# Grouped-query self-attention, cross-attention and routed LoRA feed-forward on 1024 tokens

A Trainium2 kernel in raw Bass, and a series of changes to it. Each change is traced through the code, then its result is given.

The kernel handles 1024 tokens as eight tiles of 128 and gives each engine its own instruction stream, ordered against the others only by explicit semaphores. A first part runs the grouped-query attention in phases that overlap projection, rotary embedding, softmax and output projection through the eight PSUM banks of `ps`. The cross-attention then turns normalised tiles with `turn_x`, projects queries, keys and values in units that use banks 0 to 2 through `proj2_bank`, and computes scores in groups of four banks with `scores2`. ScalarE copies each result out of PSUM and counts it in `proj2_copied`, `scores2_copied` or `x_t_ready`, and TensorE waits on these counts, or on `bias_seeded`, before it reuses a bank. The value tiles start from their bias, which a ones-by-`bias_v` matmul writes for the first three tiles and `seed_bias` for the rest; a routed LoRA feed-forward follows.

## The inputs

The reference program's inputs, by name, type and shape:

~~~text
x: float32 [8, 128, 512]
ctx_4096: float32 [8, 128, 512]
L0_attn_scales_q: float32 [4, 4096]
L0_attn_scales_k: float32 [4, 1024]
L0_attn_scales_v: float32 [4, 1024]
L0_attn_scales_o: float32 [32, 512]
L0_attn_qw_q: int32 [512, 4096]
L0_attn_qw_k: int32 [512, 1024]
L0_attn_qw_v: int32 [512, 1024]
L0_attn_qw_o: int32 [4096, 512]
L0_xattn_Wq: float32 [512, 512]
L0_xattn_bq: float32 [512]
L0_xattn_Wk: float32 [512, 512]
L0_xattn_bk: float32 [512]
L0_xattn_Wv: float32 [512, 512]
L0_xattn_bv: float32 [512]
L0_ffn_weight: float32 [512, 512]
L0_ffn_lora_A: float32 [8, 512, 16]
L0_ffn_lora_B: float32 [8, 16, 512]
L0_ffn_gw1: float32 [32, 512]
L0_ffn_gb1: float32 [32]
L0_ffn_ln_gamma: float32 [32]
L0_ffn_ln_beta: float32 [32]
L0_ffn_gw2: float32 [8, 32]
L0_ffn_gb2: float32 [8]
~~~

## The kernel

This version passes the check below. Parts that the changes do not touch are left out, as marked.

~~~python
from contextlib import ExitStack
import numpy as np
import concourse.bass as bass
from concourse import mybir
F32 = mybir.dt.float32
F32R = mybir.dt.float32r
BF16 = mybir.dt.bfloat16
I32 = mybir.dt.int32
U32 = mybir.dt.uint32
ALU = mybir.AluOpType
ACT = mybir.ActivationFunctionType
AX = mybir.AxisListType
P = 128
NB = 8
T = NB * P
D = 512
KC = D // P
NKV = 8
QPK = 4
NT = 2 + QPK
HALF = T // 2
BPH = NB // 2
ZERO = 8.0
SCALE = 1.0 / float(np.sqrt(P))
NEG = -3.0e38
XH = 16
XD = D // XH
XSCALE = 1.0 / float(np.sqrt(XD))
E = 8
R = 16
ER = E * R
GH = 4 * E
CAPACITY = float(int(3.0 * T / E))
ALPHA = 1.0 / R
EPS = 1e-5
LN_GROUPS = [[(0, 2), (2, 2), (4, 2), (6, 2)], [(0, 2), (2, 2), (4, 2), (6, 2)], [(0, 2), (2, 2), (4, 2), (6, 2)]]
K2_TILES = (1, 2, 3, 4)
UNITS = 24
SLOT = [4, 5, 6, 7, 0, 1, 2, 3]
APART = 5
ROPE_TILES = [0, 2, 3, 4, 5]
ARENA = 32768
HEADS_AT = 20480
OUTS = QPK * KC
RING = 3
LAST = 2 * NKV - 1
PRODUCTS = (
    "G0 G1 G2 O0 G3 G4 G5 G6 O1 G7 G8 G9 G10 G11 O2 O3 O4 O5 G12 O6 O7 O8 G13 G14 G15 O9 G16 G17 G18 G19 G20 "
    "G21 O10 O11 G22 G23 O12 O13 O14 O15").split()
FIRST_SUMS = "0.1 0.2 1.1 0.3 1.2 2.1 1.3 2.2 3.1 2.3 3.2 4.1 3.3 4.2 5.1 4.3 5.2 5.3".split()
TURNS = "V T0 T1 T2 T3".split()
def wait(eng, sem, value):
    if isinstance(value, int) and value <= 0:
        return
    eng.wait_ge(sem, value)
def build(nc, t, out):
    with ExitStack() as ctx:
        def sb(name, shape, dt=F32):
            return ctx.enter_context(nc.sbuf_tensor(name, shape, dt))
        def sem(name):
            return ctx.enter_context(nc.semaphore(name))
        with ExitStack() as first:
            x_hi = first.enter_context(nc.sbuf_tensor("x_hi", [P, KC, T], F32R))
            x_lo = first.enter_context(nc.sbuf_tensor("x_lo", [P, KC, T], F32R))
        late = sb("late", [P, 2 * KC * T])
        with ExitStack() as first:
            w_sb = first.enter_context(nc.sbuf_tensor("w_sb", [P, NT, KC, P], F32R))
# ... lines 68 to 75 left out
        with ExitStack() as first:
            first.enter_context(nc.sbuf_tensor("before_heads", [P, HEADS_AT], F32))
            heads_hi = first.enter_context(nc.sbuf_tensor("heads_hi", [P, 2, QPK, HALF], F32R))
            heads_lo = first.enter_context(nc.sbuf_tensor("heads_lo", [P, 2, QPK, HALF], F32R))
# ... lines 80 to 108 left out
        def scale_of(j, c, g):
            return scales[:, bass.ds((NT * KC) * j + (KC * c + g), 1)]
        def out_scale_of(j, u):
            return out_scales[:, bass.ds(OUTS * j + u, 1)]
        def y_of(half, nt):
            return y[:, half * BPH:(half + 1) * BPH, nt * P:(nt + 1) * P]
        mask = consts[:, 1, :]
        def cos_of(c):
            return consts[:, 2 if c == 0 else 4, :]
        def sin_of(c):
            return consts[:, 3 if c == 0 else 5, :]
        def by_tile(v):
            return v.rearrange("p (b q) -> p b q", q=P)
        def every_tile(v):
            return v.unsqueeze(1).broadcast_to([P, BPH, P])
# ... lines 124 to 149 left out
        def carve_late(*shape):
            n = int(np.prod(shape))
            v = late[:, late_at[0]:late_at[0] + n]
            late_at[0] += n
            return v.rearrange("p (a b) -> p a b", b=shape[1]) if len(shape) == 2 else v
# ... lines 155 to 186 left out
        bias_qk = sb("bias_qk", [P, 2 * KC])
        ones = sb("ones", [P, P])
        minus_half = sb("minus_half", [P, NB])
        stats = sb("stats", [P, NB, 6])
# ... lines 191 to 193 left out
        ps = ctx.enter_context(nc.psum_tensor("ps", [P, 8, 512], F32))
        banks = [ps[:, i, :] for i in range(8)]
        product_ps = [banks[0], banks[1], banks[2], banks[7]]
        first_ps = [0, 1, 2, 7, 3, 4, 6]
        score_ps = banks[3:5]
        turn_ps = banks[5]
        pv_ps = banks[6]
        consts_in = sem("consts_in")
        x_in = [[sem(f"x_{half}_{g}_in") for g in range(KC)] for half in range(2)]
# ... lines 203 to 246 left out
        v2_in = sem("v2_in")
        params_in = sem("params_in")
        experts_in = sem("experts_in")
        ones_ready = sem("ones_ready")
# ... lines 251 to 257 left out
        proj2_done = sem("proj2_done")
        proj2_copied = sem("proj2_copied")
        scored2 = sem("scored2")
        scores2_copied = sem("scores2_copied")
        shifted2 = sem("shifted2")
        apart2_ready = sem("apart2_ready")
        factor2_ready = sem("factor2_ready")
        soft_step = sem("soft_step")
        bias_seeded = sem("bias_seeded")
        exp2_done = sem("exp2_done")
        weights2_ready = sem("weights2_ready")
# ... lines 269 to 292 left out
        GROUPS = NT * KC
        RT = len(ROPE_TILES)
        DVE_TILES = KC - 1
        def out_by_act(u):
            return u % KC == KC - 1
        def dve_index(u):
            return DVE_TILES * (u // KC) + u % KC
        def wait_out_read(eng, p, u):
            if out_by_act(u):
                wait(eng, out_scaled, KC * p + u // KC + 1)
            else:
                wait(eng, out_added, DVE_TILES * QPK * p + dve_index(u) + 1)
        def scaled_count(p, c, g):
            if p == 0:
                return FIRST_SUMS.index(f"{c}.{g}") + 1
            return (GROUPS - NT) * p + (KC - 1) * c + g
        def summed_count(p, c):
            return scaled_count(p, c, KC - 1)
        def product_bank(name):
            return product_ps[PRODUCTS.index(name) % 4]
        def group_bank(p, u):
            if p == 0:
                return banks[first_ps[u % len(first_ps)]]
            return product_bank(f"G{u}")
        def raw_of(p, c):
            return raw_first[:, c, :] if p == 0 else raw[:, c % RING, :]
        def wait_group_read(eng, p, u):
            if u % KC == 0:
                wait(eng, act_scaled, NT * p + u // KC + 1)
            else:
                wait(eng, dve_scaled, scaled_count(p, u // KC, u % KC))
        def out_bank(p, u):
            return product_bank(f"O{u}")
# ... lines 326 to 337 left out
        def wait_product_bank(f, name):
# ... lines 339 to 344 left out
            while body >= 0:
# ... lines 346 to 352 left out
                if kind == "G" and body == LAST and u // KC in K2_TILES and u % KC == 0:
                    wait(nc.tensor, proj2_copied, K2_TILES.index(u // KC) + 1)
                    return
                if kind == "O" and body >= 1:
# ... lines 357 to 361 left out
        def att_bank(b):
            return banks[6 if b % 2 == 0 else 4]
        def turn_y_bank(b):
            return banks[3 + b % 2] if b < BPH else banks[3]
        def turn2_bank(layer, b):
            if layer == 1:
                return banks[5]
            return banks[5 + b % 2] if b < BPH else banks[3]
        def proj2_bank(i):
            if i < BPH:
                return product_bank(f"G{KC * K2_TILES[i]}")
            return banks[i % 3]
        def rope_index(p, c):
            return RT * (p - 1) + ROPE_TILES.index(c)
# ... lines 376 to 387 left out
        def _(sp):
            def load_x(half, g):
                sp.dma_start(x_stage[:, g, half * HALF:(half + 1) * HALF],
                             t["x_t"][:, g, half * HALF:(half + 1) * HALF]).then_inc(x_in[half][g], 16)
            def load_first_w(c):
                sp.dma_start(w_int[:, c], t["qkv"][0][:, c]).then_inc(w_first_in[c], 16)
# ... lines 394 to 403 left out
            def load_wo_piece(j, k):
                if k == 0:
                    wait(sp, wo_ready, QPK * j)
                if k < QPK:
                    sp.dma_start(wo_int[:, k, :], t["o"][j][:, k, :]).then_inc(wo_in, 16)
            def load_w_pieces(j, tiles):
                if 0 in tiles:
                    wait(sp, w_ready, NT * j)
                for c in tiles:
                    sp.dma_start(w_int[:, c], t["qkv"][j][:, c]).then_inc(w_in, 16)
# ... lines 414 to 420 left out
            def turn_first(c):
                wait(sp, dve_scaled, summed_count(0, c))
                i = ROPE_TILES.index(c)
                for a, b in ((0, 64), (64, 0)):
                    sp.dma_start(turned_first[a:a + 64, i, :], raw_first[b:b + 64, c, :]).then_inc(first_turned_in[i], 16)
# ... lines 426 to 433 left out
            sp.dma_start(out_scales[:, :], t["o_scales"]).then_inc(out_scales_in, 16)
            sp.dma_start(bias_qk[:, :], t["bias_qk"]).then_inc(params_in, 16)
            sp.dma_start(gw2_t[:, :], t["gw2_t"]).then_inc(params_in, 16)
            sp.dma_start(params[:, :], t["params"].partition_broadcast(P)).then_inc(params_in, 16)
            W_PIECES = [(0, 1), (2,), (3,), (4,), (5,)]
            def first_phase(j):
                for k, c in enumerate(ROPE_TILES):
                    turn(2 * j + 1, c)
                    if j == 0 and k < BPH:
                        sp.dma_start(y[:, 2 * k:2 * k + 2, :], t["x"][:, 2 * k:2 * k + 2, :]).then_inc(y_in, 16)
# ... lines 444 to 459 left out
            sp.wait_ge(group_done, GROUPS * 2 * NKV)
            sp.dma_start(bias_v, t["bias_v"].partition_broadcast(P)).then_inc(params_in, 16)
            sp.wait_ge(out_done, OUTS * 2 * NKV)
            sp.dma_start(wv2[:, :, :], t["wv2"]).then_inc(v2_in, 16)
# ... lines 464 to 472 left out
        def _(pool):
            def convert(c):
                nc.gpsimd.tensor_scalar(w_sb[:, c], w_int[:, c], -ZERO, 1.0, ALU.add, ALU.mult).then_inc(w_ready, 1)
# ... lines 476 to 482 left out
            def times_sin(p, c):
                i = rope_index(p, c)
                wait(pool, turned_in[i % 2], 32 * (i // 2 + 1))
                nc.gpsimd.tensor_tensor(by_tile(turned[:, i % 2, :]), by_tile(turned[:, i % 2, :]), every_tile(sin_of(c)),
                                        ALU.mult).then_inc(sin_done, 1)
            def rotate(p, c):
# ... lines 489 to 492 left out
                half = p % 2
                dst = (k_t if c == 0 else q_t[:, c - 2, :])[:, half * HALF:(half + 1) * HALF]
                nc.gpsimd.tensor_tensor(dst, raw_cos[:, i % 2, :], turned[:, i % 2, :], ALU.add).then_inc(rotated, 1)
            def add_part(p, u):
# ... lines 497 to 504 left out
                def cosine(c):
                    if project:
                        times_cos(f + 1, c)
                def sine(c):
                    if project:
                        times_sin(f + 1, c)
                def total(c):
                    if project:
                        rotate(f + 1, c)
# ... lines 514 to 518 left out
                def outs(*products):
                    if f > 0:
                        for u in products:
                            add_part(f - 1, u)
# ... lines 523 to 548 left out
            def first_cos(c):
                i = ROPE_TILES.index(c)
                wait(pool, dve_scaled, summed_count(0, c))
                nc.gpsimd.tensor_tensor(by_tile(cos_first[:, i, :]), by_tile(raw_first[:, c, :]),
                                        every_tile(cos_of(c)), ALU.mult).then_inc(first_cos_done[i], 1)
            def first_sin(c):
                i = ROPE_TILES.index(c)
                wait(pool, first_turned_in[i], 32)
                nc.gpsimd.tensor_tensor(by_tile(turned_first[:, i, :]), by_tile(turned_first[:, i, :]),
                                        every_tile(sin_of(c)), ALU.mult).then_inc(first_sin_done[i], 1)
            def first_total(c):
                i = ROPE_TILES.index(c)
                wait(pool, first_cos_done[i], 1)
                wait(pool, first_sin_done[i], 1)
                dst = (k_t if c == 0 else q_t[:, c - 2, :])[:, 0:HALF]
                nc.gpsimd.tensor_tensor(dst, cos_first[:, i, :], turned_first[:, i, :], ALU.add).then_inc(rotated, 1)
            first_cos(0)
# ... lines 566 to 576 left out
            nc.gpsimd.memset(minus_half[:, :], -0.5).then_inc(ones_ready, 1)
            nc.gpsimd.memset(ones[:, :], 1.0).then_inc(ones_ready, 1)
            pool.wait_ge(ones_ready, 2)
            groups = 0
# ... lines 581 to 604 left out
        def _(act):
            def cut_x(half, g):
                act.wait_ge(x_in[half][g], 16)
                nc.scalar.activation(x_hi[:, g, half * HALF:(half + 1) * HALF],
                                     x_stage[:, g, half * HALF:(half + 1) * HALF], ACT.Copy).then_inc(x_hi_ready, 1)
            def first_weights(c):
                act.wait_ge(w_first_in[c], 16)
                nc.scalar.activation(w_sb[:, c], w_int[:, c], ACT.Copy, bias=-ZERO).then_inc(w_ready, 1)
# ... lines 613 to 617 left out
            def scale_group(p, c):
                wait(act, group_done, GROUPS * p + KC * c + 1)
                wait_ring(act, p, c)
                nc.scalar.activation(raw_of(p, c), group_bank(p, KC * c), ACT.Copy,
                                     scale=scale_of(p // 2, c, 0)).then_inc(act_scaled, 1)
# ... lines 623 to 667 left out
            def copy_k2(i):
                n, half = i % KC, i // (2 * KC)
                act.wait_ge(proj2_done, i + 1)
                nc.scalar.activation(k2_t[:, n, half * HALF:(half + 1) * HALF], proj2_bank(i), ACT.Identity,
                                     bias=bias_qk[:, 4 + n:5 + n]).then_inc(proj2_copied, 1)
            def convert_wo(j, h):
                wait(act, wo_in, 16 * QPK * (j + 1))
                wait(act, out_done, OUTS * (2 * j - 1) + KC * (h + 1))
                nc.scalar.activation(wo_sb[:, h, :], wo_int[:, h, :], ACT.Copy, bias=-ZERO).then_inc(wo_ready, 1)
# ... lines 677 to 683 left out
                def exp(s):
                    if f >= 0:
                        exps(n + s)
                def seed(s):
                    if f >= 0 and n + s < NB * NKV:
                        seed_mask(n + s)
                def norm(s):
                    if f >= 0:
                        normalise(n + s)
                def copy_turned(s):
                    if f >= 0:
                        copy_probs(n + s)
                def copy_head(s):
                    if f >= 0:
                        copy_heads(n + s)
                def copy_values():
                    if f < LAST:
                        copy_v(f + 1)
                def outs(u):
                    if f > 0:
                        scale_out(f - 1, u)
                def weights(h):
                    if f >= 0 and f % 2 == 0:
                        convert_wo(f // 2, h)
# ... lines 708 to 739 left out
                outs(15)
                weights(3)
                copy_head(3)
            first_weights(1)
            scale_group(0, 0)
            first_weights(2)
            scale_group(0, 1)
            act.wait_ge(consts_in, 16)
            nc.scalar.activation(ident_b[:, :], ident, ACT.Copy).then_inc(mask_ready, 1)
            first_weights(3)
            scale_group(0, 2)
            first_weights(4)
            scale_group(0, 3)
            first_weights(5)
            copy_v(0)
            scale_group(0, 4)
            cut_x(1, 0)
            cut_x(1, 1)
            scale_group(0, 5)
            cut_x(1, 2)
            cut_x(1, 3)
            nc.scalar.activation(mask_b[:, :, :], mask.unsqueeze(1).broadcast_to([P, QPK, P]), ACT.Copy).then_inc(mask_ready, 1)
            phase(0)
            act.wait_ge(out_scales_in, 16)
            for f in range(1, LAST):
                phase(f)
            act.wait_ge(params_in, 48)
            phase(LAST)
            def copy_y(b):
                act.wait_ge(y_turned, b + 1)
                nc.scalar.activation(y[:, b, :], turn_y_bank(b), ACT.Copy).then_inc(y_ready, 1)
            def copy_x_t(layer, b, dst):
                act.wait_ge(x_turned, layer * NB + b + 1)
                nc.scalar.activation(dst[:, :, b * P:(b + 1) * P],
                                     turn2_bank(layer, b).rearrange("p (c q) -> p c q", c=KC), ACT.Copy).then_inc(x_t_ready, 1)
            def copy_q2(i):
                n, half = i % KC, i // (2 * KC + KC)
                act.wait_ge(proj2_done, i + 1)
                nc.scalar.activation(q2_t[:, n, half * HALF:(half + 1) * HALF], proj2_bank(i), ACT.Identity,
                                     bias=bias_qk[:, n:n + 1]).then_inc(proj2_copied, 1)
            def copy_scores2(b):
                act.wait_ge(scored2, b + 1)
                nc.scalar.activation(xs[:, SLOT[b], :], ps[:, 4 * (b % 2):4 * (b % 2) + 4, :].rearrange("p a n -> p (a n)"),
                                     ACT.Copy).then_inc(scores2_copied, 1)
            def exps2(b):
                act.wait_ge(shifted2, b + 1)
                nc.scalar.activation(xs[:, SLOT[b], :], xs[:, SLOT[b], :], ACT.Exp, scale=XSCALE).then_inc(exp2_done, 1)
            def seed_bias(b):
                i = 4 * KC + b
                wait(act, proj2_copied, i - 2)
                nc.scalar.activation(proj2_bank(i), bias_v, ACT.Copy).then_inc(bias_seeded, 1)
            def copy_v2(b):
                i = 4 * KC + b
                act.wait_ge(proj2_done, i + 1)
                nc.scalar.activation(v2[:, b, :], proj2_bank(i), ACT.Copy).then_inc(proj2_copied, 1)
            copy_y(0)
            copy_y(1)
            scale_out(LAST, 3)
            copy_y(2)
            copy_y(3)
            scale_out(LAST, 7)
            scale_out(LAST, 11)
            copy_x_t(0, 0, x2_t)
            copy_x_t(0, 1, x2_t)
            scale_out(LAST, 15)
            copy_x_t(0, 2, x2_t)
            copy_x_t(0, 3, x2_t)
            wait(act, part_added, QPK * 2 * NKV)
            for n in range(KC):
                copy_y(BPH + n)
                copy_q2(KC + n)
            for b in range(BPH):
                copy_scores2(b)
            act.wait_ge(params_in, 64)
            for b in range(BPH):
                copy_x_t(0, BPH + b, x2_t)
                copy_k2(2 * KC + b)
                if b > 1:
                    exps2(b - 2)
            copy_q2(12)
            exps2(2)
            copy_q2(13)
            exps2(3)
            copy_q2(14)
            copy_q2(15)
            for b in range(BPH):
                copy_scores2(BPH + b)
            copy_v2(0)
            seed_bias(3)
            act.wait_ge(apart2_ready, 1)
            nc.scalar.activation(x_c, x_c, ACT.Exp, scale=XSCALE).then_inc(factor2_ready, 1)
            exps2(4)
            copy_v2(1)
            seed_bias(4)
            exps2(5)
            exps2(6)
            copy_v2(2)
            seed_bias(5)
            exps2(7)
            for b in range(3, NB):
                copy_v2(b)
                if b + 3 < NB:
                    seed_bias(b + 3)
            def copy_att(b):
                act.wait_ge(pv2_done, b + 1)
                wait(act, att_turned, b - 1)
                nc.scalar.activation(att_t[:, b % 2, :], att_bank(b), ACT.Copy).then_inc(att_copied, 1)
            for b in range(5):
                copy_att(b)
            copy_x_t(1, 0, x3_t)
            copy_x_t(1, 1, x3_t)
            copy_att(5)
            copy_att(6)
            copy_x_t(1, 2, x3_t)
            copy_x_t(1, 3, x3_t)
            copy_att(7)
            for b in range(4, NB):
                copy_x_t(1, b, x3_t)
            for k in range(2):
                act.wait_ge(hid_turned, 1)
                nc.scalar.activation(hid_t[0:GH, k * 512:(k + 1) * 512], banks[6 + k][0:GH, :], ACT.Copy).then_inc(hid_t_ready, 1)
            act.wait_ge(diff_ready, 1)
            nc.scalar.activation(g_e2, g_diff, ACT.Exp).then_inc(e2_ready, 1)
            for k in range(2):
                act.wait_ge(tmp_turned, 1)
                nc.scalar.activation(tmp_t[:, k * 512:(k + 1) * 512], banks[6 + k], ACT.Copy).then_inc(tmp_t_ready, 1)
        @block.vector
        def _(dve):
            def cut_x(half, g):
                part = slice(half * HALF, (half + 1) * HALF)
                dve.wait_ge(x_hi_ready, KC * half + g + 1)
                nc.vector.tensor_tensor(x_lo[:, g, part], x_stage[:, g, part], x_hi[:, g, part].bitcast(F32),
                                        ALU.subtract).then_inc(x_lo_ready, 1)
            for g in range(KC):
                cut_x(0, g)
            dve.wait_ge(scales_in, 16)
            def add_group(p, c, g):
                wait(dve, group_done, GROUPS * p + KC * c + g + 1)
                if g == 1:
                    wait(dve, act_scaled, NT * p + c + 1)
                else:
                    wait(dve, dve_scaled, scaled_count(p, c, g - 1))
                acc = raw_of(p, c)
                nc.vector.scalar_tensor_tensor(acc, group_bank(p, KC * c + g), scale_of(p // 2, c, g), acc,
                                               ALU.mult, ALU.add).then_inc(dve_scaled, 1)
            def maxima(n):
                s = n % 2
                wait(dve, scored, n + 1)
                nc.vector.tensor_reduce(neg_max[:, s, :], score_ps[s][:, :].rearrange("p (h k) -> p h k", k=P),
                                        AX.X, ALU.max, negate=True).then_inc(max_done, 1)
            def inverse(n):
                s = n % 2
                wait(dve, exp_done, n + 1)
                nc.vector.reciprocal(row_inv[:, s, :], row_sum[:, s, :]).then_inc(inv_ready, 1)
# ... lines 894 to 908 left out
                def add_groups(c, *groups):
                    if f < LAST:
                        for g in groups:
                            add_group(f + 1, c, g)
                def outs(*products):
                    if f > 0:
                        for u in products:
                            add_out(f - 1, u)
                def maximum(s):
                    if f >= 0:
                        maxima(n + s)
                def inv(s):
                    if f >= 0:
                        inverse(n + s)
                def cut(s):
                    if f >= 0:
                        cut_heads(n + s)
# ... lines 926 to 957 left out
            def first_sum(name):
                add_group(0, int(name[0]), int(name[2]))
# ... lines 960 to 999 left out
            def layernorm_stats(layer, first, count, after=None, value=0):
                for b in range(first, first + count):
                    if after is not None:
                        dve.wait_ge(after, value + b + 1)
                    nc.vector.bn_stats(stats[:, b, :], y[:, b, :]).then_inc(stats_done, 1)
# ... lines 1005 to 1037 left out
            def over_groups(v):
                return v.unsqueeze(1).broadcast_to([P, 16, P])
            def by_group(v):
                return v.rearrange("p (g q) -> p g q", q=P)
            def fold(v, op, dst):
                for n in (1024, 512, 256):
                    step(nc.vector.tensor_tensor(v[:, 0:n], v[:, 0:n], v[:, n:2 * n], op))
                step(nc.vector.tensor_tensor(dst, v[:, 0:P], v[:, P:2 * P], op))
            def maximum2(h):
                first = BPH * h
                for b in range(first + 1, first + BPH):
                    dve.wait_ge(scores2_copied, b + 1)
                    step(nc.vector.tensor_tensor(x_max, xs[:, SLOT[b], :], xs[:, SLOT[first], :] if b == first + 1 else x_max,
                                                 ALU.max))
                fold(x_max, ALU.max, x_m[h])
            def shift(h):
                for b in range(BPH * h, BPH * (h + 1)):
                    nc.vector.tensor_tensor(by_group(xs[:, SLOT[b], :]), by_group(xs[:, SLOT[b], :]), over_groups(x_m[h]),
                                            ALU.subtract).then_inc(shifted2, 1)
            def add_exps(h):
                first = BPH * h
                for b in range(first + 1, first + BPH):
                    dve.wait_ge(exp2_done, b + 1)
                    step(nc.vector.tensor_tensor(x_sum, xs[:, SLOT[b], :], xs[:, SLOT[first], :] if b == first + 1 else x_sum,
                                                 ALU.add))
                fold(x_sum, ALU.add, x_s[h])
# ... lines 1064 to 1076 left out
            def weigh(b):
                nc.vector.tensor_tensor(by_group(xs[:, SLOT[b], :]), by_group(xs[:, SLOT[b], :]), over_groups(x_r[b // BPH]),
                                        ALU.mult).then_inc(weights2_ready, 1)
            def add_attended(b):
                dve.wait_ge(att_turned, b + 1)
                nc.vector.tensor_tensor(y[:, b, :].rearrange("p (d h) -> p d h", h=XH),
                                        banks[7].rearrange("p (h d) -> p d h", h=XH),
                                        y[:, b, :].rearrange("p (d h) -> p d h", h=XH), ALU.add).then_inc(attended2, 1)
            def add_main(b):
                dve.wait_ge(main_done, b + 1)
                nc.vector.tensor_tensor(y[:, b, :], banks[3 + b % 2], y[:, b, :], ALU.add).then_inc(main_added, 1)
            dve.wait_ge(normed, NB)
            weigh(0)
# ... lines 1090 to 1108 left out
            def tiles_of(v, n):
                return v.unsqueeze(1).broadcast_to([P, NB, n])
            def across(v, n):
                return v.unsqueeze(2).broadcast_to([P, NB, n])
            dve.wait_ge(params_in, 64)
            def first_products(k):
                count = min(3, NB - 3 * k)
                return ps[:, k, 0:count * (GH + ER)].rearrange("p (b c) -> p b c", b=count), slice(3 * k, 3 * k + count), count
            for k in range(3):
                products, tiles, count = first_products(k)
# ... lines 1119 to 1136 left out
            dve.wait_ge(gates_done, 1)
            then(nc.vector.tensor_tensor(gates, banks[5][:, 0:NB * E].rearrange("p (b e) -> p b e", e=E), tiles_of(gb2_b, E), ALU.add))
            for b in range(NB):
                ins = nc.vector.max(top_v[:, b, :], gates[:, b, :])
# ... lines 1141 to 1160 left out
            dve.wait_ge(counted, 1)
            then(nc.vector.tensor_scalar(allowed, banks[5][:, 64:64 + 2 * E], CAPACITY, ALPHA, ALU.is_le, ALU.mult))
            then(nc.vector.tensor_tensor(gated, gated, tiles_of(allowed, 2 * E), ALU.mult))
            then(nc.vector.tensor_tensor(w_exp, gated[:, :, 0:E], gated[:, :, E:2 * E], ALU.add))
# ... lines 1165 to 1171 left out
            for k, (first, count) in enumerate(LN_GROUPS[2]):
                for b in range(first, first + count):
                    if b < APART:
                        dve.wait_ge(lora_done, b + 1)
                        dve.wait_ge(main_added, b + 1)
                        nc.vector.tensor_tensor(y[:, b, :], banks[b % 3], y[:, b, :], ALU.add).then_inc(lora_added, 1)
                    elif b > APART:
                        add_main(b)
# ... lines 1180 to 1189 left out
        def _(pe):
# ... lines 1191 to 1203 left out
            def scores(n):
# ... lines 1205 to 1208 left out
                if n < 2:
                    nc.tensor.matmul(score_ps[s][:, :], ident_b[:, :], mask_b[:, :, :].rearrange("p h k -> p (h k)"),
                                     start=True, stop=False)
                for h in range(QPK):
                    mm = nc.tensor.matmul(score_ps[s][:, h * P:(h + 1) * P], q_t[:, h, b * P:(b + 1) * P],
                                          k_t[:, b * P:(b + 1) * P], start=False, stop=(n >= 2 or h == QPK - 1),
                                          skip_group_check=(n >= 2))
                mm.then_inc(scored, 1)
            def turn_probs(n):
# ... lines 1218 to 1229 left out
            def weigh_v(n):
# ... lines 1231 to 1235 left out
                nc.tensor.matmul(pv_ps[:, :], v_sb[:, b, :], probs_t[:, s, :, :].rearrange("p h q -> p (h q)"),
                                 start=True, stop=True).then_inc(pv_done, 1)
            def project_out(p, u):
                h, nt, half = u // KC, u % KC, p % 2
# ... lines 1240 to 1248 left out
            def channels_by_token(i, w, src):
                nt, half = i % KC, i // (2 * KC)
                for g in range(KC):
                    mm = nc.tensor.matmul(proj2_bank(i), w[:, g, nt * P:(nt + 1) * P], src[:, g, half * HALF:(half + 1) * HALF],
                                          start=(g == 0), stop=(g == KC - 1))
                mm.then_inc(proj2_done, 1)
# ... lines 1255 to 1263 left out
                def outs(*products):
                    if f > 0:
                        for u in products:
                            project_out(f - 1, u)
                def score(s):
                    if f >= 0:
                        scores(n + s)
                def turn_values():
                    if f < LAST:
                        turn_v(f + 1)
                def turn(s):
                    if f >= 0:
                        turn_probs(n + s)
                def weigh(s):
                    if f >= 0:
                        weigh_v(n + s)
# ... lines 1280 to 1310 left out
                groups(5, 2, 3)
                outs(12)
                weigh(2)
                turn(3)
                outs(13, 14, 15)
                weigh(3)
            for c in range(4):
                for g in range(KC):
                    project(0, c, g)
            pe.wait_ge(consts_in, 16)
            turn_v(0)
            for c in range(4, NT):
                for g in range(KC):
                    project(0, c, g)
            pe.wait_ge(mask_ready, 2)
            for f in range(LAST):
                phase(f)
            pe.wait_ge(k2_in, 16)
            pe.wait_ge(ctx_in, 16 * KC)
            phase(LAST)
            def turn_x(layer, b):
                pe.wait_ge(normed, layer * NB + b + 1)
                if layer == 1:
                    wait(pe, x_t_ready, NB + b)
                else:
                    wait(pe, x_t_ready, b - 1 if b < BPH else b)
                bank = turn2_bank(layer, b)
                for g in range(KC):
                    mm = nc.tensor.transpose(bank[:, g * P:(g + 1) * P], y[:, b, g * P:(g + 1) * P], ident)
                mm.then_inc(x_turned, 1)
            def turn_y(b):
                last = LAST + b // BPH
                pe.wait_ge(out_added, DVE_TILES * QPK * last)
                pe.wait_ge(part_added, QPK * last)
                wait(pe, y_ready, b - 1 if b < BPH else b)
                for nt in range(KC):
                    mm = nc.tensor.transpose(turn_y_bank(b)[:, nt * P:(nt + 1) * P], y[:, b, nt * P:(nt + 1) * P], ident)
                mm.then_inc(y_turned, 1)
            def next_unit(i, w, src):
                wait(pe, proj2_copied, i - 2)
                channels_by_token(i, w, src)
            def scores2(b):
                wait(pe, scores2_copied, b - 1)
                tokens = slice(b * P, (b + 1) * P)
                for n in range(KC):
                    for i in range(4):
                        rows = slice(XD * i, XD * i + XD)
                        mm = nc.tensor.matmul(banks[4 * (b % 2) + i][:, n * P:(n + 1) * P],
                                              k2_t[rows, n, tokens], q2_t[rows, n, tokens], start=True, stop=True)
                mm.then_inc(scored2, 1)
            def values(b):
                i = 4 * KC + b
                first = b < 3
                if first:
                    wait(pe, proj2_copied, i - 2)
                    nc.tensor.matmul(proj2_bank(i), ones[0:1, :], bias_v[0:1, :], start=True, stop=False)
                else:
                    wait(pe, bias_seeded, b - 2)
                for g in range(KC):
                    mm = nc.tensor.matmul(proj2_bank(i), ctx_t[:, g, b * P:(b + 1) * P], wv2[:, g, :],
                                          start=False, stop=not first or g == KC - 1, skip_group_check=not first)
                mm.then_inc(proj2_done, 1)
            def outs_last(*products):
                for u in products:
                    project_out(LAST, u)
            turn_y(0)
            turn_y(1)
            outs_last(0, 1, 2, 3)
            turn_y(2)
            turn_y(3)
            outs_last(4, 5, 6, 7, 8, 9, 10, 11)
            turn_x(0, 0)
            turn_x(0, 1)
            outs_last(12, 13, 14, 15)
            turn_x(0, 2)
            turn_x(0, 3)
            pe.wait_ge(q2_in, 16)
            pe.wait_ge(x_t_ready, BPH)
            pe.wait_ge(out_added, DVE_TILES * QPK * 2 * NKV)
            pe.wait_ge(part_added, QPK * 2 * NKV)
            for n in range(KC):
                turn_y(BPH + n)
                next_unit(KC + n, wq2, x2_t)
            pe.wait_ge(proj2_copied, 2 * KC)
            for b in range(BPH):
                scores2(b)
            pe.wait_ge(scores2_copied, BPH - 1)
            for b in range(BPH):
                turn_x(0, BPH + b)
                next_unit(2 * KC + b, wk2, ctx_t)
            pe.wait_ge(x_t_ready, NB)
            for n in range(KC):
                next_unit(3 * KC + n, wq2, x2_t)
            pe.wait_ge(ones_ready, 2)
            pe.wait_ge(params_in, 64)
            pe.wait_ge(v2_in, 16)
            pe.wait_ge(proj2_copied, 4 * KC)
            for b in range(BPH):
                scores2(BPH + b)
            pe.wait_ge(scores2_copied, NB - 1)
            for b in range(NB):
                values(b)
            def attend(b):
                pe.wait_ge(weights2_ready, b + 1)
                pe.wait_ge(proj2_copied, 4 * KC + b + 1)
                wait(pe, att_copied, b - 1)
                for n in range(KC):
                    for i in range(4):
                        h = 4 * n + i
                        mm = nc.tensor.matmul(att_bank(b)[32 * i:32 * i + 32, n * P:(n + 1) * P], v2[:, b, h * XD:(h + 1) * XD],
                                              xs[:, SLOT[b], (KC * i + n) * P:(KC * i + n + 1) * P], start=True, stop=True)
                mm.then_inc(pv2_done, 1)
            def turn_att(b):
                pe.wait_ge(att_copied, b + 1)
                wait(pe, attended2, b)
                for n in range(KC):
                    mm = nc.tensor.transpose(banks[7][:, n * P:(n + 1) * P], att_t[:, b % 2, n * P:(n + 1) * P], ident)
                mm.then_inc(att_turned, 1)
            def gate_and_lora(b):
                wait(pe, x_t_ready, NB + b + 1)
                for g in range(KC):
                    mm = nc.tensor.matmul(banks[b // 3][:, (b % 3) * (GH + ER):(b % 3 + 1) * (GH + ER)],
                                          x3_t[:, g, b * P:(b + 1) * P], w_ga[:, g, :], start=(g == 0), stop=(g == KC - 1))
                mm.then_inc(hidden_done, 1)
            def main(b, with_lora=False):
                wait(pe, x_t_ready, NB + b + 1)
                wait(pe, main_added, b - 1)
                for g in range(KC):
                    mm = nc.tensor.matmul(banks[3 + b % 2], x3_t[:, g, b * P:(b + 1) * P], w_main[:, g, :],
                                          start=(g == 0), stop=(g == KC - 1 and not with_lora))
                if not with_lora:
                    mm.then_inc(main_done, 1)
            def add_lora(b):
                pe.wait_ge(tmp_t_ready, b // 4 + 1)
                nc.tensor.matmul(banks[3 + b % 2], tmp_t[:, b * P:(b + 1) * P], w_b[:, :],
                                 start=False, stop=True).then_inc(main_done, 1)
            attend(0)
            attend(1)
            turn_att(0)
            attend(2)
            turn_att(1)
            attend(3)
            turn_att(2)
# ... lines 1454 to 1483 left out
            for b in range(NB):
                mm = nc.tensor.transpose(banks[6 + b // 4][0:GH, (b % 4) * P:(b % 4 + 1) * P], hid[:, b, :], ident)
            mm.then_inc(hid_turned, 1)
            main(2)
            for b in range(NB):
                if b % 4 == 0:
                    pe.wait_ge(hid_t_ready, b // 4 + 1)
                mm = nc.tensor.matmul(banks[5][:, b * E:(b + 1) * E], hid_t[0:GH, b * P:(b + 1) * P], gw2_t[:, :],
                                      start=True, stop=True)
            mm.then_inc(gates_done, 1)
            main(3)
            pe.wait_ge(onehot_ready, 2)
            for b in range(NB):
                mm = nc.tensor.matmul(banks[5][:, 64:64 + 2 * E], ones[:, :], onehot[:, b, :], start=(b == 0), stop=(b == NB - 1))
            mm.then_inc(counted, 1)
            main(4)
            main(5, with_lora=True)
            pe.wait_ge(tmp_ready, 3)
            for b in range(NB):
                mm = nc.tensor.transpose(banks[6 + b // 4][:, (b % 4) * P:(b % 4 + 1) * P], tmp[:, b, :], ident)
            mm.then_inc(tmp_turned, 1)
            def lora(b):
                pe.wait_ge(tmp_t_ready, b // 4 + 1)
                wait(pe, lora_added, b - 2)
                nc.tensor.matmul(banks[b % 3], tmp_t[:, b * P:(b + 1) * P], w_b[:, :],
                                 start=True, stop=True).then_inc(lora_done, 1)
            lora(0)
            lora(1)
            add_lora(5)
            main(6, with_lora=True)
            add_lora(6)
            lora(2)
            lora(3)
            main(7, with_lora=True)
            lora(4)
            add_lora(7)
# ... lines 1520 to 1528 left out
def lay_out(i):
    i = {k: np.asarray(v) for k, v in i.items()}
    def by_chunk(w):
        return w.reshape(-1, P, w.shape[-1]).transpose(1, 0, 2)
    def qkv(q, k, v, rows):
        q = q.reshape(rows, NKV, QPK, P).transpose(1, 2, 0, 3)
        k = k.reshape(rows, NKV, 1, P).transpose(1, 2, 0, 3)
        v = v.reshape(rows, NKV, 1, P).transpose(1, 2, 0, 3)
        return np.concatenate([k, v, q], axis=1)
# ... lines 1538 to 1552 left out
    a["bias_qk"] = np.concatenate([i["L0_xattn_bq"].reshape(KC, P).T, i["L0_xattn_bk"].reshape(KC, P).T], axis=1)
    a["bias_v"] = i["L0_xattn_bv"]
    a["w_main"] = by_chunk(i["L0_ffn_weight"].T)
    a["w_ga"] = by_chunk(np.concatenate([i["L0_ffn_gw1"].T, i["L0_ffn_lora_A"].transpose(1, 0, 2).reshape(D, ER)], axis=1))
# ... lines 1557 to 1561 left out
def kernel(**inputs):
    import concourse.bacc as _bacc
    from concourse.bass_utils import run_bass_kernel_spmd as _run
    nc = _bacc.Bacc("TRN2", target_bir_lowering=False, num_devices=1)
    arrays = {f"in_{k}": v for k, v in lay_out(inputs).items()}
    t = {k[3:]: nc.dram_tensor(k, v.shape, mybir.dt.from_np(v.dtype), kind="ExternalInput").ap() for k, v in arrays.items()}
    out = nc.dram_tensor("out", (P, NB, D), F32, kind="ExternalOutput").ap()
# ... lines 1569 to 1572 left out
~~~

## The check

Each version is built for the chip and then run in the instruction-level simulator with its race detector on. The run must end, and the outputs must be finite and agree with the reference within bounds. A version can fail by a data race (a PSUM bank conflict among them), a semaphore race, a deadlock, NaN or inf, wrong values, a read of memory that it has not written, or a refusal by the build. The simulator fills memory that was never written with NaN and refuses most reads of bytes that still belong to an earlier tile.

## Change 1, to the kernel above

This one passes the check and is taken as given; a later change starts from it.

~~~diff
--- before.py
+++ after.py
@@ -779,7 +779,7 @@
                                      bias=bias_qk[:, n:n + 1]).then_inc(proj2_copied, 1)
             def copy_scores2(b):
                 act.wait_ge(scored2, b + 1)
-                nc.scalar.activation(xs[:, SLOT[b], :], ps[:, 4 * (b % 2):4 * (b % 2) + 4, :].rearrange("p a n -> p (a n)"),
+                nc.scalar.activation(xs[:, SLOT[b], :], ps[:, 4:8, :].rearrange("p a n -> p (a n)"),
                                      ACT.Copy).then_inc(scores2_copied, 1)
             def exps2(b):
                 act.wait_ge(shifted2, b + 1)
@@ -810,36 +810,35 @@
                 copy_q2(KC + n)
             for b in range(BPH):
                 copy_scores2(b)
-            act.wait_ge(params_in, 64)
-            for b in range(BPH):
                 copy_x_t(0, BPH + b, x2_t)
                 copy_k2(2 * KC + b)
-                if b > 1:
-                    exps2(b - 2)
+            act.wait_ge(params_in, 64)
             copy_q2(12)
+            exps2(0)
+            copy_q2(13)
+            seed_bias(0)
+            exps2(1)
             exps2(2)
-            copy_q2(13)
+            copy_q2(14)
+            seed_bias(1)
             exps2(3)
-            copy_q2(14)
             copy_q2(15)
+            seed_bias(2)
             for b in range(BPH):
                 copy_scores2(BPH + b)
-            copy_v2(0)
-            seed_bias(3)
+                copy_v2(b)
+                seed_bias(b + 3)
             act.wait_ge(apart2_ready, 1)
             nc.scalar.activation(x_c, x_c, ACT.Exp, scale=XSCALE).then_inc(factor2_ready, 1)
+            copy_v2(4)
+            seed_bias(7)
             exps2(4)
-            copy_v2(1)
-            seed_bias(4)
+            copy_v2(5)
             exps2(5)
             exps2(6)
-            copy_v2(2)
-            seed_bias(5)
+            copy_v2(6)
             exps2(7)
-            for b in range(3, NB):
-                copy_v2(b)
-                if b + 3 < NB:
-                    seed_bias(b + 3)
+            copy_v2(7)
             def copy_att(b):
                 act.wait_ge(pv2_done, b + 1)
                 wait(act, att_turned, b - 1)
@@ -1350,25 +1349,20 @@
                 wait(pe, proj2_copied, i - 2)
                 channels_by_token(i, w, src)
             def scores2(b):
-                wait(pe, scores2_copied, b - 1)
+                wait(pe, scores2_copied, b)
                 tokens = slice(b * P, (b + 1) * P)
                 for n in range(KC):
                     for i in range(4):
                         rows = slice(XD * i, XD * i + XD)
-                        mm = nc.tensor.matmul(banks[4 * (b % 2) + i][:, n * P:(n + 1) * P],
+                        mm = nc.tensor.matmul(banks[4 + i][:, n * P:(n + 1) * P],
                                               k2_t[rows, n, tokens], q2_t[rows, n, tokens], start=True, stop=True)
                 mm.then_inc(scored2, 1)
             def values(b):
                 i = 4 * KC + b
-                first = b < 3
-                if first:
-                    wait(pe, proj2_copied, i - 2)
-                    nc.tensor.matmul(proj2_bank(i), ones[0:1, :], bias_v[0:1, :], start=True, stop=False)
-                else:
-                    wait(pe, bias_seeded, b - 2)
+                wait(pe, bias_seeded, b + 1)
                 for g in range(KC):
                     mm = nc.tensor.matmul(proj2_bank(i), ctx_t[:, g, b * P:(b + 1) * P], wv2[:, g, :],
-                                          start=False, stop=not first or g == KC - 1, skip_group_check=not first)
+                                          start=False, stop=True, skip_group_check=True)
                 mm.then_inc(proj2_done, 1)
             def outs_last(*products):
                 for u in products:
@@ -1394,8 +1388,6 @@
             pe.wait_ge(proj2_copied, 2 * KC)
             for b in range(BPH):
                 scores2(b)
-            pe.wait_ge(scores2_copied, BPH - 1)
-            for b in range(BPH):
                 turn_x(0, BPH + b)
                 next_unit(2 * KC + b, wk2, ctx_t)
             pe.wait_ge(x_t_ready, NB)
@@ -1407,8 +1399,8 @@
             pe.wait_ge(proj2_copied, 4 * KC)
             for b in range(BPH):
                 scores2(BPH + b)
-            pe.wait_ge(scores2_copied, NB - 1)
-            for b in range(NB):
+                values(b)
+            for b in range(BPH, NB):
                 values(b)
             def attend(b):
                 pe.wait_ge(weights2_ready, b + 1)
~~~

## Change 2, to the kernel above

~~~diff
--- before.py
+++ after.py
@@ -779,7 +779,7 @@
                                      bias=bias_qk[:, n:n + 1]).then_inc(proj2_copied, 1)
             def copy_scores2(b):
                 act.wait_ge(scored2, b + 1)
-                nc.scalar.activation(xs[:, SLOT[b], :], ps[:, 4 * (b % 2):4 * (b % 2) + 4, :].rearrange("p a n -> p (a n)"),
+                nc.scalar.activation(xs[:, SLOT[b], :], ps[:, 4:8, :].rearrange("p a n -> p (a n)"),
                                      ACT.Copy).then_inc(scores2_copied, 1)
             def exps2(b):
                 act.wait_ge(shifted2, b + 1)
~~~

copy_scores2 now reads banks 4 to 7 for every tile, while scores2 keeps alternating between the two halves of PSUM under its old wait. Two things are to be checked: whether scores2_copied orders each scores2 write to banks 4 to 7 against every copy_scores2 read of them, and whether the banks copy_scores2(b) reads hold the scores of tile b for every b.

`scores2(b)` writes `banks[4 * (b % 2) + i]`: tile 0 goes to banks 0 to 3, tile 1 to banks 4 to 7. Its `wait(pe, scores2_copied, b - 1)` has the value 0 for tile 1, and `wait` returns at once for that, so TensorE issues `scores2(1)` directly behind `scores2(0)`.

`copy_scores2(0)` waits for `scored2` to reach 1, which the last matmul of `scores2(0)` provides, and then reads `ps[:, 4:8, :]`. The sixteen matmuls of `scores2(1)` write those same four banks in that window, and only their last one brings `scored2` to 2. TensorE does not wait for this copy and the copy does not wait for `scores2(1)`, so ScalarE's read of bank 4 and TensorE's writes to it are unordered. The very first copy is a data race.

As to the contents, tiles 0, 2, 4 and 6 have their scores in banks 0 to 3, which no `copy_scores2` reads now. Their slots of `xs` receive other contents. That second fault shows only when the outputs are compared, after the race has already been met.

Verdict: it fails with a data race.

Result: the version failed with a data race.

~~~text
PsumBankConflict: PSUM bank conflict (core 0): Activation READ(ps) and the earlier PE WRITE(ps) both use PSUM bank 4, partitions 0-31, and nothing orders them: the earlier instruction is PE instruction #2027 and engine Activation is only synchronized with PE instructions through #2018. Two engines may not access one 2048-byte PSUM bank within the same 32-partition quadrant at the same time, reads included and whether or not their bytes overlap (here partitions 0-127 on PE and 0-127 on Activation): the bank is one single-ported RAM per partition and the hardware does not arbitrate. On trn2 the NEFF runs to completion and NRT reports TRAINIUM_NC_ERROR_TYPE_PSUM_COLLISION (NRT_EXEC_COMPLETED_WITH_ERR, code 1004), a colliding read can return corrupted data and a colliding Activation or DVE write is mostly dropped; measured for every pairing of a PE write, an Activation read or write and a DVE read or write in one block, clean across quadrants and across banks. Order the two with a semaphore wait, or put them on different banks. (neuron-cc's scheduler fences such pairs, in a pass concourse does not run; Tile serializes the accesses to each PSUM bank.)
[cut]
~~~

## Change 3, on top of change 1

~~~diff
--- before.py
+++ after.py
@@ -779,7 +779,7 @@
                                      bias=bias_qk[:, n:n + 1]).then_inc(proj2_copied, 1)
             def copy_scores2(b):
                 act.wait_ge(scored2, b + 1)
-                nc.scalar.activation(xs[:, SLOT[b], :], ps[:, 4:8, :].rearrange("p a n -> p (a n)"),
+                nc.scalar.activation(xs[:, SLOT[b], :], ps[:, 4 * (b % 2):4 * (b % 2) + 4, :].rearrange("p a n -> p (a n)"),
                                      ACT.Copy).then_inc(scores2_copied, 1)
             def exps2(b):
                 act.wait_ge(shifted2, b + 1)
~~~

copy_scores2 goes back to reading alternating halves of PSUM, while scores2 still writes banks 4 to 7 for every tile. Two things are to be checked: whether copy_scores2(b) reads the banks that scores2(b) filled for even b as well as odd, and whether banks 0 to 3 are free of unordered writes from turn_x, next_unit and values whenever copy_scores2 reads them.

`scores2(b)` writes `banks[4 + i]`, as in the version it starts from. `copy_scores2(b)` reads banks 4 to 7 for odd b, but for even b the slice `4 * (b % 2):4 * (b % 2) + 4` is banks 0 to 3. Four tiles are thus copied from banks without their scores, a fault of values that shows only in the comparison after the run.

Behind `scores2(0)` TensorE runs `turn_x(0, 4)` into bank 3 and `next_unit(8, wk2, ctx_t)` into `banks[8 % 3]`, bank 2. The unit's wait is `proj2_copied` at 6, reached by `copy_q2(5)`, which stands ahead of `copy_scores2(0)` on ScalarE. `turn_x(0, 4)` waits on `normed` and on `x_t_ready` at 4, the latter also reached ahead of that copy. The wait for `scores2_copied` at 1 is in `scores2(1)`, behind unit 8.

`copy_scores2(0)` needs only `scored2` at 1, which precedes unit 8. Its read of bank 2 and the unit's write there are unordered: a data race. Bank 3 is exposed likewise, next in the same read; `values(0)` against `copy_scores2(4)` comes much later.

Verdict: it fails with a data race.

Result: the version failed with a data race.

~~~text
PsumBankConflict: PSUM bank conflict (core 0): Activation READ(ps) and the earlier PE WRITE(ps) both use PSUM bank 2, partitions 0-31, and nothing orders them: the earlier instruction is PE instruction #2023 and engine Activation is only synchronized with PE instructions through #2018. Two engines may not access one 2048-byte PSUM bank within the same 32-partition quadrant at the same time, reads included and whether or not their bytes overlap (here partitions 0-127 on PE and 0-127 on Activation): the bank is one single-ported RAM per partition and the hardware does not arbitrate. On trn2 the NEFF runs to completion and NRT reports TRAINIUM_NC_ERROR_TYPE_PSUM_COLLISION (NRT_EXEC_COMPLETED_WITH_ERR, code 1004), a colliding read can return corrupted data and a colliding Activation or DVE write is mostly dropped; measured for every pairing of a PE write, an Activation read or write and a DVE read or write in one block, clean across quadrants and across banks. Order the two with a semaphore wait, or put them on different banks. (neuron-cc's scheduler fences such pairs, in a pass concourse does not run; Tile serializes the accesses to each PSUM bank.)
[cut]
~~~

## Change 4, to the kernel above

~~~diff
--- before.py
+++ after.py
@@ -1407,8 +1407,8 @@
             pe.wait_ge(proj2_copied, 4 * KC)
             for b in range(BPH):
                 scores2(BPH + b)
-            pe.wait_ge(scores2_copied, NB - 1)
-            for b in range(NB):
+                values(b)
+            for b in range(BPH, NB):
                 values(b)
             def attend(b):
                 pe.wait_ge(weights2_ready, b + 1)
~~~

The second half's scores2 calls are now interleaved with the first four values calls, and the wait on scores2_copied between the two loops is gone. Two things are to be checked: whether the wait of values(3) on bias_seeded can be met with ScalarE's order unchanged, and whether copy_scores2 has read the scores in proj2_bank(4 * KC + b) before values(b) writes there.

`values(3)` waits for `bias_seeded` at 1, which `seed_bias(3)` raises on ScalarE behind `copy_scores2(4)` to `copy_scores2(7)` and `copy_v2(0)`. Those need `scored2` up to 8 and `proj2_done` at 17, and `scores2(7)` and `values(0)` stand ahead of `values(3)` on TensorE. `scores2(7)` itself needs six score copies, which are available. That wait can be met.

`scores2(4)` writes banks 0 to 3, with the scores of i = 1 in bank 1 from rows 32 to 63. Directly behind it `values(0)` writes `banks[16 % 3]`, bank 1. Its wait is `proj2_copied` at 14, already covered by the preceding `pe.wait_ge(proj2_copied, 4 * KC)`, so it does not wait for the scores to be read.

Its first matmul has `ones[0:1, :]` at partition 0 as stationary operand, a different 32-row tile. The Trainium skill (PSUM — Partial Sum Buffer) says that different row tiles must not write one bank and quadrant together. The two matmuls collide in bank 1, a data race. `copy_scores2(4)`, also unordered, must first await `scored2` at 5.

Verdict: it fails with a data race.

Result: the version failed with a data race.

~~~text
PsumBankConflict: PSUM bank conflict (core 0): PE WRITE(ps) and the earlier PE WRITE(ps) both use PSUM bank 1, partitions 0-31, and nothing orders them: the earlier instruction is PE instruction #2128 and engine PE is only synchronized with PE instructions through #2114. PSUM collision: two Tensor Engine matmuls from different row tiles (stationary operands at SBUF partitions 32 and 0, tiling mode 32x128) write the same PSUM bank quadrant (partitions 0-127 and 0-127) without ordering. The PE array runs different row tiles of one tiling mode concurrently; on trn2 this is NRT error 1004 (PSUM_COLLISION) at 4 or more fp32 columns per matmul and silently wrong sums at 1-2 columns. Order the two with a semaphore wait, or put them on different banks. (neuron-cc's scheduler fences such pairs, in a pass concourse does not run; Tile serializes the accesses to each PSUM bank.)
[cut]
~~~
